# A change to a kernel

A Trainium2 kernel in raw Bass for eight cores. Each change is traced through the code before it is run; then its result is given, and at the end why.

## The inputs

From the reference program:

~~~python
kernel_name = 'mk_seq_postln_d2_jaxref_1024_09e852'
~~~

The reference program's inputs, by name, type and shape, before any split over the cores:

~~~text
L0_attn_x: float32 [8, 2048, 1024]
L0_attn_wq: float32 [1024, 256]
L0_attn_bq: float32 [256]
L0_attn_wqc: float32 [256, 896]
L0_attn_bqc: float32 [896]
L0_attn_wqr: float32 [1024, 128]
L0_attn_bqr: float32 [128]
L0_attn_wkv: float32 [1024, 256]
L0_attn_bkv: float32 [256]
L0_attn_wkr: float32 [1024, 128]
L0_attn_bkr: float32 [128]
L0_attn_wkc: float32 [256, 896]
L0_attn_bkc: float32 [896]
L0_attn_wv: float32 [256, 1024]
L0_attn_bv: float32 [1024]
L0_attn_wo: float32 [1024, 1024]
L0_attn_bo: float32 [1024]
L0_ffn_Wg: float32 [1024, 32]
L0_ffn_W1: float32 [32, 1024, 512]
L0_ffn_W2: float32 [32, 512, 1024]
L0_ffn_W3: float32 [32, 1024, 512]
L0_ffn_Ws1: float32 [1024, 1024]
L0_ffn_Ws2: float32 [1024, 1024]
L0_ffn_Ws3: float32 [1024, 1024]
L1_attn_wq: float32 [64, 1024]
L1_attn_wk: float32 [64, 1024]
L1_attn_wv: float32 [64, 1024]
L1_attn_wo: float32 [1024, 64]
L1_ffn_w_gate: int32 [3072, 1024]
L1_ffn_w_up: int32 [3072, 1024]
L1_ffn_w_down: int32 [1024, 3072]
~~~

## The kernel

This version passes the check below. Parts that the changes do not touch are left out, as marked.

~~~python
import math
import numpy as np
import ml_dtypes
import concourse.bass as bass
import concourse.mybir as mybir
from concourse.bass import IndirectOffsetOnAxis
from concourse.bass_utils import run_bass_kernel_spmd
F32 = mybir.dt.float32
BF16 = mybir.dt.bfloat16
I32 = mybir.dt.int32
U32 = mybir.dt.uint32
U8 = mybir.dt.uint8
AF = mybir.ActivationFunctionType
ALU = mybir.AluOpType
AX = mybir.AxisListType
S = 2048
D = 1024
NCH = 4
EXP = 32
CAP = 384
NBLK = EXP * 3
# ... lines 22 to 25 left out
UNITS = [(c, dd) for c in range(NCH) for dd in range(8)]
FIRST = [0]
for _c, _dd in UNITS:
    FIRST.append(FIRST[-1] + 4 * (_c + 1))
NSTEP = FIRST[-1]
STEP = []
for _u, (_c, _dd) in enumerate(UNITS):
    for _kb in range(4 * (_c + 1)):
        STEP.append((_u, _c, _dd, _kb))
# ... lines 35 to 41 stand in the diff
    + [(34, 2), (34, 3), (35, 2), (35, 3)] + [(36 + f, c) for f in range(6) for c in range(NCH)]
HSLOT = {u: i % 2 for i, u in enumerate(SWI)}
BANK = {"b0": 0, "b1": 1, "b2": 2, "b3": 3, "b4": 4, "b5": 5, "f6": 6, "f7": 7,
        "p0": 0, "p1": 2, "d4": 4, "d5": 5}
def source(p):
    if p < 2:
        return "sh", p
    if p < 34:
        e = p - 2
        return ("direct", e) if e in DIRECT else ("ex", e)
    if p < 36:
        return "sh", p - 34
    return "ffn", p - 36
def weights_ready(p):
    if source(p)[0] == "direct":
        n = 2 if 5 <= p < 36 else 6
        return [("wd", p, i) for i in range(n)]
    return [("wl", p)]
LOADED = {}
_sum = {}
for _p in range(42):
# ... lines 63 to 65 left out
    _sum[_q] = (_a + 64, _b + 32) if _kind == "direct" else (_a + 16, _b + 16)
    LOADED[_p] = ("w13_" + _q,) + _sum[_q] + ("w2_" + _q,)
# ... lines 68 to 87 stand in the diff
        put(end + 2, ("LN", u, 0))
        put(end + 2, ("EV", u, 0))
        put(end + 2, ("LN", u, 1))
# ... lines 91 to 97 stand in the diff
        end = NSTEP + 9 if c == 2 else FIRST[8 * (c + 2)] - 4
        for i, it in enumerate(items):
            put(begin + (end - begin) * i / len(items), it)
            if it == ("op", 7, 1):
                put(begin + (end - begin) * i / len(items), ("ly", 3))
    return extra
# ... lines 104 to 125 stand in the diff
            seq.append(("S", g))
        if 2 <= g < NSTEP + 2:
            seq.append(("X", g - 2))
        if g == NSTEP + 1:
# ... lines 130 to 137 stand in the diff
    for i, (p, c) in enumerate(units):
        for m in range(4):
            swi.append(("gu", p, c, m))
            if i:
                q, b = units[i - 1]
# ... lines 143 to 149 stand in the diff
                swi += rest
                rest = []
                swi.append(("lt", 3))
# ... lines 153 to 163 stand in the diff
                    seq += weights_ready(4)
            elif m < 3:
                seq += [("ed", e - 1, 2 * m), ("ed", e - 1, 2 * m + 1), ("sc", 3 * (e - 1) + m)]
# ... lines 167 to 174 stand in the diff
                seq += [("wd", e + 3, 2 * m + 2), ("wd", e + 3, 2 * m + 3)]
    units = SWI[36:40]
    for i, (p, c) in enumerate(units):
        for m in range(4):
            seq.append(("gu", p, c, m))
            if i == 0:
                if m < 3:
                    seq += [("ed", 31, 2 * m), ("ed", 31, 2 * m + 1), ("sc", 93 + m)]
                    if m == 2:
                        seq.append(("wl", 36))
# ... lines 185 to 241 left out
class SelfSem:
# ... lines 243 to 246 left out
    def mark(self, instr):
        self.n += 1
        return instr.then_inc(self.handle, 1)
    def wait(self):
        self.eng.wait_ge(self.handle, self.n)
class Kern:
    def __init__(self):
# ... lines 254 to 257 left out
        self.taken = {}
# ... lines 259 to 282 left out
        self.xn1 = dmid("xn1", [S, D], BF16)
        self.x1d = dmid("x1d", [16, 128, 1024], BF16)
        self.slots = dmid("slots", [128 * NBLK, 4], I32)
        self.pairs = dmid("pairs", [4 * S, D], BF16)
# ... lines 287 to 289 left out
        self.psum = nc.alloc_psum_tensor("psum", [128, 4096], F32).ap()
        self.bA = sb("bA_s", [128, 6], F32)
        self.bqc = sb("bqc_s", [128, 7], F32)
        self.bkc = sb("bkc_s", [128, 7], F32)
# ... lines 294 to 296 left out
        self.identb = sb("identb_s", [128, 128], BF16)
        self.identf = sb("identf_s", [128, 128], F32)
        self.sel = sb("sel_s", [128, 64], BF16)
# ... lines 300 to 303 left out
        self.nrm8 = sb("nrm8", [8, 16], F32)
        self.nr = sb("nr", [8, 8], F32)
        self.diag8 = sb("diag8", [8, 8], F32)
# ... lines 307 to 325 left out
    def memory(self):
# ... lines 327 to 333 left out
        self.xt = [h(23552 + 8192 * i, 4096).rearrange("p (k n) -> p k n", k=8) for i in range(2)]
        self.lat = {"kv": h(39936, 1024).rearrange("p (k n) -> p k n", k=2),
                    "q": h(41984, 1024).rearrange("p (k n) -> p k n", k=2)}
        self.bv_b = f(44032, 1024)
# ... lines 338 to 341 left out
        self.rope = {"q": f(180224, 512), "k": f(182272, 512)}
# ... lines 343 to 349 stand in the diff
        self.xb = [h(194560 + 2048 * i, 1024) for i in range(2)]
# ... lines 351 to 356 left out
        self.ones8 = f(205824, 128)[0:8, :]
# ... lines 358 to 362 left out
        self.w13 = [w.rearrange("p (g k n) -> p g k n", g=2, k=8) for w in self.w13f]
# ... lines 364 to 371 stand in the diff
        self.xb2 = [h(192512 + 2048 * i, 1024) for i in range(2)]
# ... lines 373 to 383 left out
    def bank(self, slot, n=1):
        b = BANK[slot]
        return self.psum[:, b * 512:(b + n) * 512]
    def take(self, slot, key):
        n = self.taken.get(slot, 0)
        self.taken[slot] = n + 1
        self.filled[key] = (slot, n + 1)
        return n, self["free_" + slot], self["full_" + slot]
# ... lines 392 to 395 left out
    def use(self, key):
        slot, n = self.filled[key]
        return self["full_" + slot], n, self["free_" + slot], slot
def swi_last(p):
    if 2 <= p < 34:
        return ("ed", p - 2, 5)
# ... lines 402 to 407 stand in the diff
        t.wait_ge(K["wA%d" % m], 16)
    if m == 0:
        t.wait_ge(K["xt%d" % (c % 2)], 32 * (c // 2 + 1))
    slot = "b%d" % ((28 * c + m) % 6)
    n, free, full = K.take(slot, ("A", c, m))
# ... lines 413 to 415 left out
        mm = t.matmul(K.bank(slot), K.wA[:, m, k, :], x[:, k, :], start=(k == 0), stop=(k == 7))
    mm.then_inc(full, 1)
def pe_value(K, t, c, j):
    tt, hf = j // 2, j % 2
# ... lines 420 to 422 left out
        full, n, evacuated, slot = K.use(("A", c, 1))
        t.wait_ge(evacuated, n)
    slot = "b%d" % ((28 * c + 6 + j) % 6)
    n, free, full = K.take(slot, ("V", c, j))
# ... lines 427 to 429 left out
        mm = t.matmul(K.bank(slot), K.lat["kv"][:, k, tt * 128:(tt + 1) * 128],
                      K.wv[:, k, hf * 512:(hf + 1) * 512], start=(k == 0), stop=(k == 1))
    mm.then_inc(full, 1)
def pe_content(K, t, c, i):
# ... lines 434 to 438 left out
    if i == 7:
        full, n, evacuated, slot = K.use(("A", c, 3))
        t.wait_ge(evacuated, n)
    slot = "b%d" % ((28 * c + 14 + i) % 6)
    n, free, full = K.take(slot, ("C", c, i))
# ... lines 444 to 446 left out
    for k in range(2):
        mm = t.matmul(K.bank(slot), K.wc[nm][:, k, m * 128:(m + 1) * 128], src[:, k, :],
# ... lines 449 to 474 stand in the diff
        for b in range(6):
            t.wait_ge(K["free_b%d" % b], K.taken["b%d" % b])
        t.wait_ge(K["g7"], 8)
    if g >= 2:
        t.wait_ge(K["exp"], g - 1)
    j = max(kb - 4 * c, 0)
    ps = K.psum[:, (g % 2) * 1024:(g % 2 + 1) * 1024].rearrange("p (i n) -> p i n", i=2)
    for i in range(2):
        po = 64 * i
        mm = t.matmul(ps[:, i, 128 * j:512],
# ... lines 485 to 515 stand in the diff
        mm = t.matmul(K.bank(slot), K.q[:, c, k, r * 128:(r + 1) * 128],
# ... lines 517 to 523 stand in the diff
        t.wait_ge(K["yn1"], tt + 1)
    for j in range(4):
        k = 4 * hf + j
        mm = t.transpose(K.bank(slot)[:, j * 128:(j + 1) * 128], K.y[:, tt, k * 128:(k + 1) * 128],
# ... lines 528 to 534 stand in the diff
        f, m, evacuated, s = K.use(("tp", tt, hf))
        t.wait_ge(evacuated, m)
    for k in range(8):
        mm = t.matmul(K.bank(slot)[:, 0:32], K.xtf[:, k, :], K.wg[:, k * 32:(k + 1) * 32],
# ... lines 539 to 549 stand in the diff
        mm = t.matmul(o, K.allone, K.mrun, start=False, stop=True)
    mm.then_inc(full, 1)
def act_proj(K, a, c, m):
# ... lines 553 to 564 stand in the diff
    nm, m = ("k", i) if i < 7 else ("q", i - 7)
    full, n, free, slot = K.use(("C", c, i))
    a.wait_ge(full, n)
    dst = K.k[:, c, m, :] if nm == "k" else K.q[:, c, m, :]
    b = K.bkc if nm == "k" else K.bqc
    a.activation(dst, K.bank(slot), AF.Gelu, bias=b[:, m:m + 1]).then_inc(free, 1)
def act_rope_gelu(K, a, c):
    a.wait_ge(K["roped"], 2 * c + 2)
    a.activation(K.q[:, c, 7, :], K.rope["q"], AF.Gelu).then_inc(K["g7"], 1)
    a.activation(K.k[:, c, 7, :], K.rope["k"], AF.Gelu).then_inc(K["g7"], 1)
def act_exp(K, a, g):
    u, c, dd, kb = STEP[g]
    a.wait_ge(K["score"], g + 1)
    if dd == 0 and kb == 0:
        full, n, copied, slot = K.use(("B", c))
        a.wait_ge(copied, n)
    if g >= 3:
        a.wait_ge(K["ctx"], g - 2)
    j = max(kb - 4 * c, 0)
    ps = K.psum[:, (g % 2) * 1024:(g % 2 + 1) * 1024].rearrange("p (i n) -> p i n", i=2)
    a.activation(K.E[g % 3][:, :, 128 * j:512], ps[:, :, 128 * j:512], AF.Exp,
                 bias=K.negmb[:, c * 8 + dd:c * 8 + dd + 1], scale=0.125).then_inc(K["exp"], 1)
def act_recip(K, a, u, i):
    rb = K.rb[u % 2]
    if i == 0:
# ... lines 590 to 599 stand in the diff
def act_route(K, a, c):
# ... lines 601 to 603 left out
def rsqrt(K, v, own, x, half, r, a):
    bits = r.bitcast(I32)
    v.tensor_scalar(half, x, -0.5, None, ALU.mult)
    own.mark(v.tensor_scalar(bits, x.bitcast(I32), 1, None, ALU.arith_shift_right))
    own.wait()
    own.mark(v.tensor_scalar(bits, bits, -1.0, RSQRT_MAGIC, ALU.mult, ALU.add))
    own.wait()
    for _ in range(3):
        own.mark(v.tensor_tensor(a, r, r, ALU.mult))
        own.wait()
        own.mark(v.tensor_tensor(a, a, half, ALU.mult))
        own.wait()
        own.mark(v.scalar_tensor_tensor(r, a, 1.5, r, ALU.add, ALU.mult))
        own.wait()
def dve_value(K, v, c, j):
# ... lines 619 to 625 stand in the diff
                    K.bv_b[:, hf * 512:(hf + 1) * 512].rearrange("p (d i n) -> p d i n", d=4, i=2),
                    ALU.add).then_inc(free, 1)
def dve_rope(K, v, own, c):
    for i, nm in enumerate("qk"):
# ... lines 630 to 633 left out
        v.tensor_tensor(r, r, K.sin[c % 2], ALU.mult)
        own.mark(v.tensor_tensor(x, x, K.cos[c % 2], ALU.mult))
        own.wait()
        v.tensor_tensor(x, x, r, ALU.add).then_inc(K["roped"], 1)
def dve_square(K, v, c, i):
    dd = i % 8
    if dd < 7:
        full, n, free, slot = K.use(("C", c, dd + (7 if i < 8 else 0)))
# ... lines 642 to 663 stand in the diff
        own.mark(v.tensor_copy(K.nr[:, 2:3], K.nrm8[:, 4:5]))
    own.wait()
    own.mark(v.tensor_tensor(K.nr[:, 3:4], K.nrm8[:, c:c + 1], K.nr[:, 2:3], ALU.mult))
    own.wait()
    own.mark(v.tensor_scalar(K.nr[:, 3:4], K.nr[:, 3:4], 1e-20, None, ALU.max))
    own.wait()
    rsqrt(K, v, own, K.nr[:, 3:4], K.nr[:, 4:5], K.nr[:, 5:6], K.nr[:, 6:7])
    own.mark(v.tensor_scalar(K.nr[:, 5:6], K.nr[:, 5:6], K.nr[:, 3:4], -0.125, ALU.mult, ALU.mult))
    own.wait()
    v.tensor_scalar(K.diag8, K.ident8, K.nr[:, 5:6], None, ALU.mult).then_inc(K["diag"], 1)
def dve_negmb(K, v, c):
    full, n, free, slot = K.use(("B", c))
    v.wait_ge(full, n)
    v.tensor_copy(K.negmb[:, c * 8:(c + 1) * 8], K.bank(slot)[:, 0:8]).then_inc(free, 1)
def dve_mask(K, v, g):
    u, c, dd, kb = STEP[g]
    j = kb - 4 * c
    e = K.E[g % 3][:, :, 128 * j:128 * j + 128]
    v.wait_ge(K["exp"], g + 1)
    v.tensor_tensor(e, e, K.tri.rearrange("p (i n) -> p i n", i=2), ALU.mult).then_inc(K["msk"], 1)
def dve_evac(K, v, u, i):
    cx, p = K.cx[u % 2], 64 * i
    if i:
        v.wait_ge(K["ctx"], FIRST[u + 1])
        if u >= 2:
# ... lines 689 to 695 stand in the diff
    v.wait_ge(K["cxe"], 2 * u + 2)
    v.tensor_tensor(K.q[:, c, dd, :], K.cx[u % 2], K.rb[u % 2], ALU.mult).then_inc(K["nrm"], 1)
# ... lines 698 to 703 left out
    full, n, free, slot = K.use(("op", tt, hf))
# ... lines 705 to 711 left out
def dve_stats(K, v, own, norm, c, lo, hi):
# ... lines 713 to 719 left out
    own.wait()
    mean = mv[:, lo:hi, 0:1].rearrange("p t o -> p (t o)")
    own.mark(v.tensor_scalar(col(56), mv[:, lo:hi, 1:2].rearrange("p t o -> p (t o)"), LNEPS, None, ALU.add))
    own.wait()
    rsqrt(K, v, own, col(56), col(60), col(68), col(64))
    v.scalar_tensor_tensor(col(72), mean, -1.0, col(68), ALU.mult, ALU.mult).then_inc(K["rstd%d" % norm], 1)
# ... lines 726 to 728 left out
def dve_norm1_row(K, v, tt):
# ... lines 730 to 733 left out
    v.tensor_scalar(K.xb[tt % 2], K.y[:, tt, :], rstd, shift, ALU.mult, ALU.add).then_inc(K["xb1"], 1)
def dve_norm1_y(K, v, tt):
# ... lines 736 to 738 left out
    v.tensor_scalar(y, y, rstd, shift, ALU.mult, ALU.add).then_inc(K["yn1"], 1)
def dve_transpose32(K, v, tt, hf):
    full, n, free, slot = K.use(("tp", tt, hf))
# ... lines 742 to 749 left out
    for hf in range(2):
        full, n, free, slot = K.use(("tp", tt, hf))
# ... lines 752 to 756 left out
    full, n, free, slot = K.use(("rt", tt))
    v.wait_ge(full, n)
    v.tensor_copy(K.lgc[:, (tt % 4) * 32:(tt % 4) * 32 + 32], K.bank(slot)[:, 0:32]).then_inc(free, 1)
def dve_choose(K, v, own, c):
    for r in range(4):
        full, n, free, slot = K.use(("rt", 4 * c + r))
# ... lines 763 to 766 left out
    own.wait()
# ... lines 768 to 776 left out
    v.tensor_tensor(K.t4.rearrange("p (t r) -> p t r", t=4), m3[:, :, 0:4],
                    m3[:, :, 0:1].broadcast_to([128, 4, 4]), ALU.subtract).then_inc(K["rsub"], 1)
    own.wait()
    own.mark(v.tensor_copy(K.ixf.rearrange("p (t r) -> p t r", t=4),
                           K.ix8.rearrange("p (t e) -> p t e", t=4)[:, :, 0:4]))
    own.wait()
# ... lines 783 to 786 left out
    own.wait()
    own.mark(v.reduce_sum(K.tmp[:, 0:128].rearrange("p (t e) -> p t e", t=4),
                          K.oh.rearrange("p (t r e) -> p t e r", t=4, r=4), axis=AX.X))
    own.wait()
    v.tensor_copy(K.M, K.tmp[:, 0:128]).then_inc(K["M"], 1)
def dve_slots(K, v, own, c):
    full, n, free, slot = K.use(("pf", c))
    v.wait_ge(full, n)
    pr = K.bank(slot)[:, 0:128].rearrange("p (t o e) -> p t o e", t=4, o=1)
    v.tensor_tensor(K.tmp.rearrange("p (t r e) -> p t r e", t=4, r=4),
                    K.oh.rearrange("p (t r e) -> p t r e", t=4, r=4),
                    pr.broadcast_to([128, 4, 4, 32]), ALU.mult).then_inc(free, 1)
# ... lines 799 to 804 left out
    own.wait()
# ... lines 806 to 809 left out
    own.wait()
    own.mark(v.scalar_tensor_tensor(K.jj, K.pos, 256.0, K.jj, ALU.is_ge, ALU.add))
    own.mark(v.scalar_tensor_tensor(K.rk, K.pos, float(NBLK), K.rk, ALU.mult, ALU.add))
    own.wait()
    own.mark(v.scalar_tensor_tensor(K.rk, K.ixf, 3.0, K.rk, ALU.mult, ALU.add))
    own.wait()
    own.mark(v.scalar_tensor_tensor(K.rk, K.jj, float(1 - 128 * NBLK), K.rk, ALU.mult, ALU.add))
    own.wait()
# ... lines 818 to 821 left out
    own.wait()
    own.mark(v.reciprocal(K.se, K.se))
    own.wait()
    pw = K.payload.bitcast(F32).rearrange("p (t r w) -> p t r w", t=16, r=4)
    v.tensor_tensor(pw[:, 4 * c:4 * c + 4, :, 2:3].rearrange("p t r o -> p t (r o)"),
                    K.t4.rearrange("p (t r) -> p t r", t=4),
                    K.se.rearrange("p (t o) -> p t o", o=1).broadcast_to([128, 4, 4]),
                    ALU.mult).then_inc(K["slot"], 1)
# ... lines 830 to 839 left out
    slot = "p%d" % (m % 2)
    n, free, full = K.take(slot, ("gu", p, c, m))
# ... lines 842 to 851 left out
    r, hf = j // 2, j % 2
    if j == 0:
        t.wait_ge(K[LOADED[p][3]], LOADED[p][2])
        full, n, multiplied, slot = K.use(("gu", p, c, 2))
        t.wait_ge(multiplied, n)
        full, n, multiplied, slot = K.use(("gu", p, c, 3))
        t.wait_ge(multiplied, n)
    slot = "d%d" % (4 + hf)
    n, free, full = K.take(slot, ("dn", p, c, j))
# ... lines 861 to 863 left out
        mm = t.matmul(K.bank(slot), hb[:, k, r * 128:(r + 1) * 128],
                      K.w2[s][:, k, hf * 512:(hf + 1) * 512], start=(k == 0), stop=(k == 3))
# ... lines 866 to 874 left out
    slot = "p%d" % (m % 2)
    n, free, full = K.take(slot, ("eg", e, m))
# ... lines 877 to 883 left out
def pe_expert_down(K, t, e, j):
    s, hb = (e + 2) % 3, K.h[HSLOT[e + 2, None]]
    r, hf = j // 2, j % 2
    if j == 0:
        t.wait_ge(K[LOADED[e + 2][3]], LOADED[e + 2][2])
        full, n, multiplied, slot = K.use(("eg", e, 2))
        t.wait_ge(multiplied, n)
        full, n, multiplied, slot = K.use(("eg", e, 3))
        t.wait_ge(multiplied, n)
    slot = "d%d" % (4 + hf)
    n, free, full = K.take(slot, ("ed", e, j))
    t.wait_ge(free, n)
    for k in range(4):
        mm = t.matmul(K.bank(slot), hb[:, k, r * 128:(r + 1) * 128],
                      K.w2[s][:, k, hf * 512:(hf + 1) * 512], start=(k == 0), stop=(k == 3))
    mm.then_inc(full, 1)
def pe_rows(K, t, b):
# ... lines 901 to 910 stand in the diff
    n, free, full = K.take(slot, ("cb", tt, hf))
    t.wait_ge(free, n)
    t.wait_ge(K["yr%d" % (i % 3)], 16 * (i // 3 + 1))
    for r in range(4):
        mm = t.matmul(K.bank(slot), K.identb, K.yr[i % 3][:, r, :], start=(r == 0), stop=(r == 3))
    mm.then_inc(full, 1)
def pe_rows_back(K, t, tt, norm):
    slot = fslot(tt)
    n, free, full = K.take(slot, ("t%d" % norm, tt))
# ... lines 920 to 922 left out
        mm = t.transpose(K.bank(slot).bitcast(BF16)[:, k * 128:(k + 1) * 128],
                         K.xb2[tt % 2][:, k * 128:(k + 1) * 128], K.identb)
    mm.then_inc(full, 1)
def pe_keyval(K, t, tt):
    slot = fslot(tt)
    n, free, full = K.take(slot, ("kv", tt))
# ... lines 929 to 934 left out
        mm = t.matmul(K.bank(slot)[:, 0:128], K.xT[:, tt, k, :], K.l1wkv[:, k, :],
                      start=(k == 0), stop=(k == 7))
    mm.then_inc(full, 1)
def pe_query(K, t, c):
    slot = "d%d" % (4 + c % 2)
    n, free, full = K.take(slot, ("Q", c))
    t.wait_ge(free, n)
    for tt in (4 * c + 2, 4 * c + 3):
# ... lines 943 to 946 left out
        mm = t.matmul(o, K.l1wq[:, k, :], K.xT[:, 4 * c:4 * c + 4, k, :], start=(k == 0), stop=(k == 7))
    mm.then_inc(full, 1)
def pe_energy(K, t):
    n, free, full = K.take("p0", ("en",))
    t.wait_ge(free, n)
    for tt in (14, 15):
        f, m, evacuated, s = K.use(("kv", tt))
        t.wait_ge(evacuated, m)
    for tt in range(16):
        mm = t.matmul(K.bank("p0")[0:64, 0:64], K.kv[:, tt, 0:64], K.kv[:, tt, 64:128],
                      start=(tt == 0), stop=(tt == 15))
    mm.then_inc(full, 1)
def pe_linear_context(K, t, c):
    slot = fslot(c)
    n, free, full = K.take(slot, ("cx", c))
# ... lines 962 to 968 left out
    slot = "d%d" % (4 + hf)
    n, free, full = K.take(slot, ("ou", tt, hf))
# ... lines 971 to 976 left out
    full, n, free, slot = K.use(("gu", p, c, m))
# ... lines 978 to 981 left out
    full, n, free, slot = K.use(("eg", e, m))
# ... lines 983 to 985 left out
def act_rows(K, a, b):
    full, n, free, slot = K.use(("tr", b))
# ... lines 988 to 990 left out
def act_expert_down(K, a, e, j):
# ... lines 992 to 994 left out
    full, n, free, slot = K.use(("ed", e, j))
    a.wait_ge(full, n)
# ... lines 997 to 1005 stand in the diff
    a.wait_ge(K["row%d" % norm], tt + 1)
    y = K.y[:, tt, :]
    a.activation(y, y, AF.Identity, bias=shift, scale=rstd).then_inc(K["yn%d" % norm], 1)
def act_rows_back(K, a, tt, norm):
    full, n, free, slot = K.use(("t%d" % norm, tt))
# ... lines 1011 to 1014 left out
    full, n, free, slot = K.use(("Q", c))
# ... lines 1016 to 1019 left out
    full, n, free, slot = K.use(("cx", c))
    a.wait_ge(full, n)
    a.copy(K.l1c[:, c, :], K.bank(slot)[0:64, :]).then_inc(free, 1)
def act_final(K, a, tt):
# ... lines 1024 to 1026 left out
    a.activation(y, y, AF.Identity, bias=shift, scale=rstd).then_inc(K["outa"], 1)
def silu_count(u, m):
    return 4 * SWI.index(u) + m + 1
def dve_up(K, v, p, c, m):
    full, n, free, slot = K.use(("gu", p, c, m))
    v.wait_ge(K["silu"], silu_count((p, c), m))
    hb = K.h[HSLOT[p, c]][:, m, :]
    v.tensor_tensor(hb, hb, K.bank(slot, 2)[:, 512:1024], ALU.mult).then_inc(free, 1)
def dve_down(K, v, p, c, j):
    full, n, free, slot = K.use(("dn", p, c, j))
    tt, hf = 4 * c + j // 2, j % 2
# ... lines 1038 to 1048 left out
    if p >= 36:
        v.scalar_tensor_tensor(y, K.bank(slot), INVQ * INVQ, y, ALU.mult, ALU.add).then_inc(free, 1)
# ... lines 1051 to 1059 left out
def dve_expert_up(K, v, e, m):
    full, n, free, slot = K.use(("eg", e, m))
    v.wait_ge(K["silu"], silu_count((e + 2, None), m))
    hb = K.h[HSLOT[e + 2, None]][:, m, 0:CAP]
    v.tensor_tensor(hb, hb, K.bank(slot, 2)[:, 512:512 + CAP], ALU.mult).then_inc(free, 1)
def dve_expert_down(K, v, e, j):
    if j % 2:
        return
# ... lines 1068 to 1079 stand in the diff
    c = tt // 4
    y = K.y[:, tt, hf * 512:(hf + 1) * 512]
# ... lines 1082 to 1094 left out
        full, n, free, slot = K.use(prior)
# ... lines 1096 to 1099 left out
    full, n, free, slot = K.use(("kv", tt))
# ... lines 1101 to 1103 left out
    full, n, free, slot = K.use(("en",))
# ... lines 1105 to 1107 left out
    full, n, free, slot = K.use(("ou", tt, hf))
# ... lines 1109 to 1119 left out
def dve_final(K, v, tt):
# ... lines 1121 to 1123 left out
    v.tensor_scalar(y, y, rstd, shift, ALU.mult, ALU.add).then_inc(K["outv"], 1)
def tensor_program(K, t):
    for it in SEQ:
        kind, at = it[0], it[1:]
# ... lines 1128 to 1161 left out
        elif kind in ("t2", "t3"):
# ... lines 1163 to 1173 left out
def scalar_program(K, a):
    for it in SEQ:
        kind, at = it[0], it[1:]
# ... lines 1177 to 1196 left out
        elif kind in ("M2", "N2"):
            act_norm_y(K, a, at[0], 2 if kind == "M2" else 3)
        elif kind in ("t2", "t3"):
# ... lines 1200 to 1202 left out
        elif kind == "cx":
# ... lines 1204 to 1206 left out
def vector_program(K, v):
    own = SelfSem(v, K["dve"])
    v.memset(K.mrun, 0.0)
    for it in SEQ:
        kind, at = it[0], it[1:]
        if kind == "V":
# ... lines 1213 to 1220 stand in the diff
            dve_negmb(K, v, *at)
        elif kind == "S":
            if STEP[at[0]][3] >= 4 * STEP[at[0]][1]:
                dve_mask(K, v, *at)
        elif kind == "EV":
# ... lines 1226 to 1232 stand in the diff
        elif kind == "MS":
            dve_stats(K, v, own, *at)
        elif kind == "L2":
# ... lines 1236 to 1246 stand in the diff
        elif kind == "R3":
            dve_slots(K, v, own, *at)
        elif kind == "gu":
# ... lines 1250 to 1270 left out
def pool_input(K, g, c):
    x = K.d["xt"][c].rearrange("p (k n) -> p k n", k=8)
    for i in range(2):
        g.dma_start(K.xt[c % 2][:, 4 * i:4 * i + 4, :],
                    x[:, 4 * i:4 * i + 4, :]).then_inc(K["xt%d" % (c % 2)], 16)
def pool_cast(K, g, k):
    if k >= 2:
        g.wait_ge(K["cast%d" % (k % 2)], 16 * (k // 2))
    kind, i = CASTS[k]
    src = K.d["wsh" if kind == "sh" else "wex"][i]
    g.dma_start(K.stage[kind][i], src, max_dma_last_dim=4096).then_inc(K["cast%d" % (k % 2)], 16)
def pool_residual(K, g, c):
    g.wait_ge(K["ly%d" % c], 16)
# ... lines 1284 to 1286 left out
def pool_slots(K, g, c):
# ... lines 1288 to 1290 left out
    for i in range(16 * c, 16 * c + 16):
        g.indirect_dma_start(K.slots, IndirectOffsetOnAxis(K.sidx[:, i:i + 1], 0),
                             K.payload[:, 4 * i:4 * i + 4], None, bounds_check=K.edge["slots"],
                             oob_is_err=False).then_inc(K["sl"], 16)
def pool_gather(K, g, b):
    if b == 0:
        g.wait_ge(K["tabs"], 16)
        g.wait_ge(K["xn0"], 128)
        g.wait_ge(K["xn1"], 128)
        for i in range(4):
# ... lines 1301 to 1318 stand in the diff
        full, n, free, slot = K.use(swi_last(p - 3))
        g.wait_ge(full, n)
    src = K.d["wex"][w][:, 2048 * i:2048 * (i + 1)]
    if i < 4:
# ... lines 1323 to 1325 left out
def pool_ffn_weights(K, g, p):
    s, (kind, w) = p % 3, source(p)
    full, n, free, slot = K.use(swi_last(p - 3))
    g.wait_ge(full, n)
# ... lines 1330 to 1337 stand in the diff
def gpsimd_program(K, g):
    K.edge = {"slots": g.to_reg(128 * NBLK - 1), "rows": g.to_reg(S - 1), "pairs": g.to_reg(4 * S - 1)}
# ... lines 1340 to 1349 left out
    for it in SEQ:
        kind, at = it[0], it[1:]
# ... lines 1352 to 1373 left out
def sync_rope_tables(K, s, c):
    s.dma_start(K.cos[c % 2], K.d["ropecos"][:, c * 512:(c + 1) * 512]).then_inc(K["cs%d" % (c % 2)], 16)
    s.dma_start(K.sin[c % 2], K.d["ropesin"][:, c * 512:(c + 1) * 512]).then_inc(K["cs%d" % (c % 2)], 16)
def sync_rotate(K, s, c, m):
    nm = "q" if m == 4 else "k"
    full, n, evacuated, slot = K.use(("A", c, m))
# ... lines 1380 to 1382 left out
def sync_rows_in(K, s, c):
    if c == 0:
        full, n, free, slot = K.use(("C", 3, 13))
# ... lines 1386 to 1390 left out
        for hf in range(2):
            full, n, free, slot = K.use(("op", 7, hf))
            s.wait_ge(full, n)
    s.dma_start(K.y[:, 4 * c:4 * c + 4, :],
                K.d["bo"].rearrange("o (t d) -> o t d", t=1).broadcast_to([128, 4, D])).then_inc(
                    K["ly%d" % c], 16)
def sync_weights(K, s, p):
    kind, w = source(p)
    if p < 2:
        s.wait_ge(K["ctx"], NSTEP)
    elif p == 2:
        for hf in range(2):
# ... lines 1403 to 1405 left out
        full, n, free, slot = K.use(swi_last(p - 3))
        s.wait_ge(full, n)
    k = CASTS.index((kind, w))
    s.wait_ge(K["cast%d" % (k % 2)], 16 * (k // 2 + 1))
    st = K.stage[kind][w]
    s.dma_start(K.w13f[p % 3], st[:, 0:8192]).then_inc(K[LOADED[p][0]], 16)
# ... lines 1412 to 1421 stand in the diff
    s.dma_start(K.tri, d["tri"]).then_inc(K["const"], 16)
    s.dma_start(K.upper, d["upper"]).then_inc(K["const"], 16)
    s.dma_start(K.allone, d["allone"]).then_inc(K["const"], 16)
    s.dma_start(K.identb, d["identb"]).then_inc(K["const"], 16)
    s.dma_start(K.identf, d["identf"]).then_inc(K["const"], 16)
# ... lines 1427 to 1433 stand in the diff
    for it in SEQ:
        kind, at = it[0], it[1:]
        if kind == "A" and at[1] >= 4:
            sync_rotate(K, s, *at)
        elif kind == "RP" and at[0] < 2:
            s.wait_ge(K["roped"], 2 * at[0] + 2)
            sync_rope_tables(K, s, at[0] + 2)
        elif kind == "ly":
            sync_rows_in(K, s, *at)
        elif kind == "L2":
            tt = at[0]
            s.wait_ge(K["xb1"], tt + 1)
            s.dma_start(K.xn1[tt * 128:(tt + 1) * 128, :], K.xb[tt % 2]).then_inc(K["xn%d" % (tt % 2)], 16)
# ... lines 1447 to 1455 left out
        elif kind == "tabs":
            s.wait_ge(K["sl"], 16 * 64)
            s.dma_start(K.tabs, K.slots.rearrange("(p b) w -> p (b w)", p=128)).then_inc(K["tabs"], 16)
        elif kind == "wl" and source(at[0])[0] in ("sh", "ex"):
            sync_weights(K, s, *at)
        elif kind == "yl":
# ... lines 1462 to 1469 stand in the diff
            s.dma_start(K.yr[i % 3],
                        K.pairs.rearrange("(p r) d -> p r d", r=4)[tt * 128:(tt + 1) * 128, :,
# ... lines 1472 to 1480 left out
    K = Kern()
# ... lines 1482 to 1498 left out
def tiles(w, k):
    return np.ascontiguousarray(w.reshape(k, 128, -1).transpose(1, 0, 2).reshape(128, -1))
def prep_shared(inputs):
# ... lines 1502 to 1529 left out
    sel = np.zeros((128, 8, 8), bf)
    for dd in range(8):
# ... lines 1532 to 1562 left out
    K = build_program()
# ... lines 1564 to 1567 left out
        m["xt"] = np.stack([tiles(np.ascontiguousarray(x[c, 512 * i:512 * (i + 1)].T), 8)
                            for i in range(NCH)])
# ... lines 1570 to 1572 left out
~~~

## The check

Each version is built for the chip and then run in the instruction-level simulator with its race detector on. The run must end, and the outputs must be finite and agree with the reference within bounds. A version can fail by a data race, a semaphore race, a deadlock, NaN or inf, wrong values, a read of memory that it has not written, or a refusal by the build. The simulator fills memory that was never written with NaN and refuses most reads of bytes that still belong to an earlier tile. The race detector takes semaphore waits and drains, with what follows from them, as order. Queue order serves between TensorE's matmuls and transposes, except in the row-tile case below; on another engine it does not order a compute instruction's write after an earlier compute instruction's read, whatever the distance. It also counts as data races, when nothing orders them, two engines on one PSUM bank and 32-partition quadrant, reads included; two matmuls from different row tiles of one tiling mode into one bank and quadrant; and two Pool instructions in which different Q7 cores both read or both write the same 16 partitions, the cores being counted from each operand's start partition. A wait on an engine's compute instruction covers its earlier compute instructions. Most reads of SBUF or PSUM bytes last written under another tensor's name are refused, padding included.

## Change 1, to the kernel above

~~~diff
--- before.py
+++ after.py
@@ -35,7 +35,7 @@
 MASKED = [0]
 for _u, _c, _dd, _kb in STEP:
     MASKED.append(MASKED[-1] + (_kb >= 4 * _c))
-DIRECT = tuple(e for e in range(EXP) if e % 2 == 1)
+DIRECT = tuple(e for e in range(EXP) if e % 4 != 3)
 STAGED = tuple(e for e in range(EXP) if e not in DIRECT)
 CASTS = [("sh", 0), ("sh", 1)] + [("ex", e) for e in STAGED]
 SWI = [(0, 0), (0, 1), (1, 0), (1, 1)] + [(2 + e, None) for e in range(EXP)] \
@@ -68,20 +68,31 @@
 def norm_one(tiles):
     a, b, c, d = tiles
     q = a // 4
-    out = [("op", a, 0), ("op", a, 1), ("op", b, 0), ("op", b, 1), ("op", c, 0), ("op", c, 1),
-           ("op", d, 0), ("op", d, 1), ("L1", q), ("L2", a), ("L3", a), ("tp", a, 0), ("L2", b),
-           ("tp", a, 1), ("L3", b), ("xt", a), ("rt", a), ("tp", b, 0), ("L2", c), ("tp", b, 1),
-           ("L3", c), ("xt", b), ("rt", b), ("tp", c, 0), ("L2", d), ("tp", c, 1), ("L3", d), ("xt", c),
-           ("rt", c), ("tp", d, 0), ("tp", d, 1), ("xt", d), ("rt", d)]
+    out = []
+    for t in tiles:
+        out += [("op", t, 0), ("oa", t, 0), ("op", t, 1), ("oa", t, 1)]
+    out += [("L1", q), ("L2", a), ("L3", a)]
+    for t in tiles:
+        out += [("tp", t, 0), ("te", t, 0), ("tp", t, 1)]
+        if t < d:
+            out.append(("L2", t + 1))
+        out += [("te", t, 1), ("xt", t), ("rt", t)]
+        if t < d:
+            out.append(("L3", t + 1))
+        out.append(("re", t))
     return out + [("R2", q), ("RX", q), ("pf", q), ("R3", q)]
 def attention_plan():
     extra = {}
     def put(pos, item):
         extra.setdefault(int(pos), []).append(item)
+    put(1, ("B", 2))
     for i in range(16):
-        put(2 + 1.6 * i, ("N", 3, i))
-    put(29, ("NM", 3))
-    put(31, ("B", 3))
+        put(1 + 1.7 * i, ("SQ", 3, i))
+        put(2 + 1.7 * i, ("N", 3, i))
+        if i % 8 == 7:
+            put(3 + 1.7 * i, ("NX", 3, i // 8))
+    put(30, ("NM", 3))
+    put(32, ("B", 3))
     for u in range(32):
         end = FIRST[u + 1] - 1
         put(end + 2, ("EV", u, 1))
@@ -91,7 +102,7 @@
         put(end + 4, ("LN", u, 2))
         put(end + 6, ("NO", u))
     for k in range(2, len(CASTS)):
-        put(15 * (k - 2) + 8, ("cast", k))
+        put(30 * (k - 2) + 20, ("cast", k))
     for c in range(3):
         items = norm_one([4 * c + t for t in range(4)])
         begin = FIRST[8 * (c + 1)] + 10
@@ -104,22 +115,34 @@
 def build_sequence():
     seq = []
     for c in range(NCH):
-        seq += [("A", c, m) for m in range(6)]
+        seq += [("A", c, m) for m in range(3)]
+        if c:
+            seq.append(("G7", c - 1))
+        seq += [("A", c, m) for m in range(3, 6)]
         if c + 2 < NCH:
             seq.append(("lx", c + 2))
         if c == 1:
             seq += [("lwo",), ("cast", 0)]
+        if c >= 2:
+            seq.append(("B", c - 2))
+        if c:
+            seq += [("SQ", c - 1, i) for i in range(3)]
         seq += [("V", c, j) for j in range(8)]
-        seq.append(("RP", c))
-        for i in range(14):
-            seq.append(("C", c, i))
-            if i == 9:
-                seq.append(("G7", c))
+        for i in range(16):
+            if c and i < 13:
+                seq.append(("SQ", c - 1, i + 3))
+            if i < 14:
+                seq.append(("C", c, i))
             if c:
                 seq.append(("N", c - 1, i))
+            if c and i == 8:
+                seq.append(("NX", c - 1, 0))
         if c:
-            seq += [("N", c - 1, 14), ("N", c - 1, 15), ("NM", c - 1), ("B", c - 1)]
-    seq += [("ly", 0), ("cast", 1), ("ly", 1), ("ly", 2)]
+            seq.append(("NX", c - 1, 1))
+        seq.append(("RP", c))
+        if c:
+            seq.append(("NM", c - 1))
+    seq += [("G7", 3), ("ly", 0), ("cast", 1), ("ly", 1), ("ly", 2)]
     extra = attention_plan()
     for g in range(NSTEP + 12):
         if g < NSTEP:
@@ -130,8 +153,8 @@
             seq += [("wl", 0), ("lt", 0), ("lt", 1), ("wl", 1)]
         seq += extra.get(g, [])
     late = norm_one([12, 13, 14, 15])
-    first = [it for it in late if it[0] in ("op", "L1")]
-    rest = [it for it in late if it[0] not in ("op", "L1")]
+    first = [it for it in late if it[0] in ("op", "oa", "L1")]
+    rest = [it for it in late if it[0] not in ("op", "oa", "L1")]
     seq += first + [("lt", 2), ("wl", 2)]
     swi = []
     units = SWI[:4]
@@ -143,7 +166,7 @@
                 swi += [("dn", q, b, 2 * m), ("dn", q, b, 2 * m + 1)]
                 if m == 3 and b == 1:
                     swi += weights_ready(q + 3)
-            take = 4
+            take = 5
             swi += rest[:take]
             del rest[:take]
             if (i, m) == (2, 0):
@@ -153,11 +176,13 @@
             if (i, m) == (2, 2):
                 swi += [("tabs",)] + [("gt", b) for b in range(4)]
             if i == 3 and m >= 1:
-                swi += [("tr", m - 1), ("gt", m + 3)]
+                swi.append(("tr", m - 1))
     seq += swi
     for e in range(EXP):
         for m in range(4):
             seq.append(("eg", e, m))
+            if (e, m) == (0, 0):
+                seq += [("gt", b) for b in range(4, 11)]
             if e == 0:
                 seq += [("dn", 1, 1, 2 * m), ("dn", 1, 1, 2 * m + 1)]
                 if m == 3:
@@ -167,8 +192,8 @@
             if e + 1 < EXP and m < 3:
                 b = 3 * (e + 1) + m
                 seq.append(("tr", b))
-                if b + 4 < NBLK:
-                    seq.append(("gt", b + 4))
+                if b + 8 < NBLK:
+                    seq.append(("gt", b + 8))
             if e and m == 2:
                 seq += weights_ready(e + 4)
             if source(e + 3)[0] == "direct" and e >= 2 and m < 2:
@@ -343,7 +368,7 @@
         self.rot = {"q": f(184320, 512), "k": f(186368, 512)}
         self.cos = [f(188416 + 4096 * i, 512) for i in range(2)]
         self.sin = [f(190464 + 4096 * i, 512) for i in range(2)]
-        self.sq = [h(198656 + 1024 * i, 512) for i in range(2)]
+        self.sq = [h(198656 + 1024 * i, 512) for i in range(4)]
         self.E = [h(180224 + 2048 * i, 1024).rearrange("p (i n) -> p i n", i=2) for i in range(3)]
         self.cx = [f(186368 + 2048 * i, 512) for i in range(2)]
         self.rb = [f(190464 + 2048 * i, 512) for i in range(2)]
@@ -364,8 +389,8 @@
         self.w2 = [w.rearrange("p (k n) -> p k n", k=4) for w in self.w2f]
         self.h = [h(172032 + 4096 * i, 2048).rearrange("p (k n) -> p k n", k=4) for i in range(2)]
         self.xe = [h(180224 + 6144 * i, 3072).rearrange("p (k n) -> p k n", k=8) for i in range(2)]
-        self.xg = [h(192512 + 2048 * i, 1024) for i in range(4)]
-        self.og = [h(200704 + 2048 * i, 1024) for i in range(2)]
+        self.xg = [h(o + 2048 * i, 1024) for o in (192512, 90112) for i in range(4)]
+        self.og = [h(o, 1024) for o in (200704, 202752, 81920, 83968, 86016, 88064)]
         self.tabs = self.at(204800, 384, I32)
         self.tabw = f(204800, 384)
         self.yr = [h(180224 + 4096 * i, 2048).rearrange("p (r n) -> p r n", r=4) for i in range(3)]
@@ -402,6 +427,11 @@
     return ("dn", p, 1 if p < 2 else 3, 7)
 def fslot(i):
     return "f6" if i % 2 == 0 else "f7"
+def norm_slot(tt, i):
+    return "f7" if tt < 12 else fslot(i)
+def context_bank(K, u, i):
+    b = 4 + (2 * u + i) % 3
+    return K.psum[:, b * 512:(b + 1) * 512]
 def pe_proj(K, t, c, m):
     x = K.xt[c % 2]
     if c == 0:
@@ -449,26 +479,27 @@
                       start=(k == 0), stop=(k == 1))
     mm.then_inc(full, 1)
 def pe_norms(K, t, c, i):
-    slot = "f6" if i < 8 else "f7"
+    slot = "f6" if i < 8 and c < 3 else "f7"
     if i % 8 == 0:
         n, free, full = K.take(slot, ("N", c, i // 8))
         if c == 0 and i == 0:
-            t.wait_ge(K["const"], 16 * 15)
+            t.wait_ge(K["const"], 16 * 11)
         if n:
             t.wait_ge(free, n)
     t.wait_ge(K["sq"], 16 * c + i + 1)
     dd = i % 8
-    mm = t.matmul(K.bank(slot)[0:8, :], K.sel[:, dd * 8:(dd + 1) * 8], K.sq[i % 2],
+    mm = t.matmul(K.bank(slot)[0:8, :], K.sel[:, dd * 8:(dd + 1) * 8], K.sq[i % 4],
                   start=(dd == 0), stop=(dd == 7))
     if dd == 7:
         mm.then_inc(K["full_" + slot], 1)
     else:
         mm.then_inc(K["sqmm"], 1)
 def pe_bound(K, t, c):
-    n, free, full = K.take("f6", ("B", c))
+    slot = "f6" if c < 2 else "f7"
+    n, free, full = K.take(slot, ("B", c))
     t.wait_ge(free, n)
     t.wait_ge(K["diag"], c + 1)
-    t.matmul(K.bank("f6")[:, 0:8], K.ones8, K.diag8, start=True, stop=True).then_inc(full, 1)
+    t.matmul(K.bank(slot)[:, 0:8], K.ones8, K.diag8, start=True, stop=True).then_inc(full, 1)
 def pe_score(K, t, g):
     u, c, dd, kb = STEP[g]
     if g == 0:
@@ -485,31 +516,38 @@
                       K.k[po:po + 64, kb // 4, dd, (kb % 4) * 128:(kb % 4 + 1) * 128],
                       K.q[po:po + 64, c, dd, 128 * j:512], start=True, stop=True)
     mm.then_inc(K["score"], 1)
+def pe_head(K, t, g, i):
+    u, c, dd, kb = STEP[g]
+    j = max(kb - 4 * c, 0)
+    return t.matmul(context_bank(K, u, i)[:, 128 * j:512], K.v[:, kb, dd, 64 * i:64 * i + 128],
+                    K.E[g % 3][:, i, 128 * j:512], start=(kb == 0), stop=(kb == 4 * c + 3))
 def pe_context(K, t, g):
     u, c, dd, kb = STEP[g]
-    nkb = 4 * (c + 1)
     if g == 0:
         t.wait_ge(K["vone"], 1)
+        t.wait_ge(K["free_f6"], K.taken["f6"])
     if kb >= 4 * c:
         t.wait_ge(K["msk"], MASKED[g + 1])
     else:
         t.wait_ge(K["exp"], g + 1)
+    if kb == 0 and u >= 2:
+        t.wait_ge(K["cxe"], 2 * u - 2)
+        t.wait_ge(K["lns"], 2 * u - 2)
+    pe_head(K, t, g, 0)
     if kb == 0 and u:
+        return
+    if kb == 1 and u:
         t.wait_ge(K["cxe"], 2 * u)
         t.wait_ge(K["lns"], 2 * u)
-    j = max(kb - 4 * c, 0)
-    e = K.E[g % 3]
-    t.matmul(K.bank("d4")[:, 128 * j:512], K.v[:, kb, dd, 0:128], e[:, 0, 128 * j:512],
-             start=(kb == 0), stop=(kb == nkb - 1))
-    t.matmul(K.bank("d5")[:, 128 * j:512], K.v[:, kb, dd, 64:192], e[:, 1, 128 * j:512],
-             start=(kb == 0), stop=(kb == nkb - 1)).then_inc(K["ctx"], 1)
+        pe_head(K, t, g - 1, 1).then_inc(K["ctx"], 1)
+    pe_head(K, t, g, 1).then_inc(K["ctx"], 1)
 def pe_outproj(K, t, tt, hf):
     c, r = tt // 4, tt % 4
     if tt == 0 and hf == 0:
         t.wait_ge(K["wo"], 16)
     if r == 0 and hf == 0:
         t.wait_ge(K["nrm"], 8 * (c + 1))
-    slot = fslot(hf)
+    slot = norm_slot(tt, hf)
     n, free, full = K.take(slot, ("op", tt, hf))
     t.wait_ge(free, n)
     for k in range(8):
@@ -517,7 +555,7 @@
                       K.wo[:, k, hf * 512:(hf + 1) * 512], start=(k == 0), stop=(k == 7))
     mm.then_inc(full, 1)
 def pe_transpose32(K, t, tt, hf):
-    slot = fslot(hf)
+    slot = norm_slot(tt, hf)
     n, free, full = K.take(slot, ("tp", tt, hf))
     t.wait_ge(free, n)
     if hf == 0:
@@ -528,7 +566,7 @@
                          K.identf)
     mm.then_inc(full, 1)
 def pe_router(K, t, tt):
-    slot = fslot(tt)
+    slot = norm_slot(tt, tt)
     n, free, full = K.take(slot, ("rt", tt))
     t.wait_ge(free, n)
     for hf in range(2):
@@ -539,11 +577,12 @@
                       start=(k == 0), stop=(k == 7))
     mm.then_inc(full, 1)
 def pe_prefix(K, t, c):
-    n, free, full = K.take("f6", ("pf", c))
+    slot = norm_slot(4 * c, 0)
+    n, free, full = K.take(slot, ("pf", c))
     t.wait_ge(free, n)
     t.wait_ge(K["M"], c + 1)
     for r in range(4):
-        o = K.bank("f6")[:, r * 32:(r + 1) * 32]
+        o = K.bank(slot)[:, r * 32:(r + 1) * 32]
         mm = t.matmul(o, K.upper, K.M[:, r * 32:(r + 1) * 32], start=True, stop=False)
         for s in range(r):
             mm = t.matmul(o, K.allone, K.M[:, s * 32:(s + 1) * 32], start=False, stop=False)
@@ -553,12 +592,14 @@
     full, n, free, slot = K.use(("A", c, m))
     a.wait_ge(full, n)
     if c == 0 and m == 0:
-        a.wait_ge(K["const"], 16 * 15)
+        a.wait_ge(K["bias"], 64)
     ps = K.bank(slot)
     if m < 4:
         dst = K.lat["kv" if m < 2 else "q"][:, m % 2, :]
         a.activation(dst, ps, AF.Gelu, bias=K.bA[:, m:m + 1]).then_inc(free, 1)
     else:
+        if c:
+            a.wait_ge(K["g7"], 2 * c)
         a.activation(K.rope["q" if m == 4 else "k"], ps, AF.Identity,
                      bias=K.bA[:, m:m + 1]).then_inc(free, 1)
 def act_content(K, a, c, i):
@@ -590,10 +631,11 @@
         a.wait_ge(K["ctx"], FIRST[u + 1])
         if u >= 2:
             a.wait_ge(K["nrm"], u - 1)
-        a.activation(rb[0:64, :], K.bank("d4")[64:128, :], AF.Ln).then_inc(K["lns"], 1)
+        a.activation(rb[0:64, :], context_bank(K, u, 0)[64:128, :], AF.Ln).then_inc(K["lns"], 1)
     elif i == 1:
+        a.wait_ge(K["ctx"], FIRST[u + 1])
         a.wait_ge(K["cxe"], 2 * u + 1)
-        a.activation(rb[64:128, :], K.bank("d5")[0:64, :], AF.Ln).then_inc(K["lns"], 1)
+        a.activation(rb[64:128, :], context_bank(K, u, 1)[0:64, :], AF.Ln).then_inc(K["lns"], 1)
     else:
         a.wait_ge(K["lns"], 2 * u + 2)
         a.activation(rb, rb, AF.Exp, scale=-1.0).then_inc(K["rcp"], 1)
@@ -619,7 +661,7 @@
     tt, hf = 4 * c + j // 2, j % 2
     full, n, free, slot = K.use(("V", c, j))
     if c == 0 and j == 0:
-        v.wait_ge(K["const"], 16 * 15)
+        v.wait_ge(K["bias"], 64)
     v.wait_ge(full, n)
     dst = K.v[:, tt, 4 * hf:4 * hf + 4, :].rearrange("p d (b n) -> p d b n", b=3)[:, :, 0:3:2, :]
     v.tensor_tensor(dst, K.bank(slot).rearrange("p (d i n) -> p d i n", d=4, i=2),
@@ -642,22 +684,22 @@
         v.wait_ge(free, n)
     else:
         v.wait_ge(K["g7"], 2 * c + 1 + i // 8)
-    freed = 16 * c + i - 2
+    freed = 16 * c + i - 4
     if freed >= 0 and freed % 8 == 7:
         full, n, free, slot = K.use(("N", freed // 16, freed % 16 // 8))
         v.wait_ge(full, n)
     elif freed >= 0:
         v.wait_ge(K["sqmm"], freed + 1 - (freed + 1) // 8)
     x = (K.q if i < 8 else K.k)[:, c, dd, :]
-    v.tensor_tensor(K.sq[i % 2], x, x, ALU.mult).then_inc(K["sq"], 1)
+    v.tensor_tensor(K.sq[i % 4], x, x, ALU.mult).then_inc(K["sq"], 1)
+def dve_norm_max(K, v, own, c, i):
+    full, n, free, slot = K.use(("N", c, i))
+    v.wait_ge(full, n)
+    v.reduce_max(K.nrm8[:, 4 * i + c:4 * i + c + 1], K.bank(slot)[0:8, :], axis=AX.X).then_inc(free, 1)
+    v.wait_ge(free, n)
 def dve_bound(K, v, own, c):
-    for i in range(2):
-        full, n, free, slot = K.use(("N", c, i))
-        v.wait_ge(full, n)
-        own.mark(v.reduce_max(K.nrm8[:, 4 * i + c:4 * i + c + 1], K.bank(slot)[0:8, :], axis=AX.X))
-        own.wait()
-        v.tensor_scalar(K.nr[:, i:i + 1], K.nrm8[:, 4 * i + c:4 * i + c + 1], 1.0, None,
-                        ALU.mult).then_inc(free, 1)
+    if c == 0:
+        v.wait_ge(K["const"], 16 * 11)
     if c:
         own.mark(v.reduce_max(K.nr[:, 2:3], K.nrm8[:, 4:4 + c + 1], axis=AX.X))
     else:
@@ -689,7 +731,7 @@
             v.wait_ge(K["nrm"], u - 1)
     else:
         v.wait_ge(K["lns"], 2 * u + 1)
-    v.tensor_copy(cx[p:p + 64, :], K.bank("d%d" % (4 + i))[p:p + 64, :]).then_inc(K["cxe"], 1)
+    v.tensor_copy(cx[p:p + 64, :], context_bank(K, u, i)[p:p + 64, :]).then_inc(K["cxe"], 1)
 def dve_norm(K, v, u):
     c, dd = UNITS[u]
     v.wait_ge(K["rcp"], u + 1)
@@ -901,10 +943,10 @@
     slot = fslot(b)
     n, free, full = K.take(slot, ("tr", b))
     t.wait_ge(free, n)
-    t.wait_ge(K["xg%d" % (b % 4)], 16 * (b // 4 + 1))
+    t.wait_ge(K["xg%d" % (b % 8)], 16 * (b // 8 + 1))
     for k in range(8):
         mm = t.transpose(K.bank(slot).bitcast(BF16)[:, k * 128:(k + 1) * 128],
-                         K.xg[b % 4][:, k * 128:(k + 1) * 128], K.identb)
+                         K.xg[b % 8][:, k * 128:(k + 1) * 128], K.identb)
     mm.then_inc(full, 1)
 def pe_combine(K, t, tt, hf):
     slot, i = fslot(hf), 2 * tt + hf
@@ -997,9 +1039,9 @@
     if b == 0:
         a.wait_ge(K["tabs"], 16)
         a.wait_ge(K["x1s"], 256)
-    if b >= 2:
-        a.wait_ge(K["sct%d" % (b % 2)], 16 * (b // 2))
-    a.activation(K.og[b % 2][:, 512:1024], K.bank(slot), AF.Copy,
+    if b >= 6:
+        a.wait_ge(K["sct%d" % (b % 6)], 16 * (b // 6))
+    a.activation(K.og[b % 6][:, 512:1024], K.bank(slot), AF.Copy,
                  scale=K.tabw[:, 4 * b + 2:4 * b + 3]).then_inc(free, 1)
 def act_norm_y(K, a, tt, norm):
     _, rstd, shift = K.stat(tt)
@@ -1068,12 +1110,12 @@
     b = 3 * e + j // 2
     full, n, free, slot = K.use(("ed", e, j))
     v.wait_ge(full, n)
-    if b >= 2:
-        v.wait_ge(K["sct%d" % (b % 2)], 16 * (b // 2))
+    if b >= 6:
+        v.wait_ge(K["sct%d" % (b % 6)], 16 * (b // 6))
     if b == 0:
         v.wait_ge(K["tabs"], 16)
         v.wait_ge(K["x1s"], 256)
-    v.tensor_scalar(K.og[b % 2][:, 0:512], K.bank(slot), K.tabw[:, 4 * b + 2:4 * b + 3], None,
+    v.tensor_scalar(K.og[b % 6][:, 0:512], K.bank(slot), K.tabw[:, 4 * b + 2:4 * b + 3], None,
                     ALU.mult).then_inc(free, 1)
 def dve_combine(K, v, tt, hf):
     full, n, free, slot = K.use(("cb", tt, hf))
@@ -1213,8 +1255,10 @@
             dve_value(K, v, *at)
         elif kind == "RP":
             dve_rope(K, v, own, *at)
-        elif kind == "N":
+        elif kind == "SQ":
             dve_square(K, v, *at)
+        elif kind == "NX":
+            dve_norm_max(K, v, own, *at)
         elif kind == "NM":
             dve_bound(K, v, own, *at)
         elif kind == "B":
@@ -1226,7 +1270,7 @@
             dve_evac(K, v, *at)
         elif kind == "NO":
             dve_norm(K, v, *at)
-        elif kind == "op":
+        elif kind == "oa":
             dve_outproj(K, v, *at)
         elif kind == "L1":
             dve_stats(K, v, own, 1, at[0], 0, 4)
@@ -1236,11 +1280,11 @@
             dve_norm1_row(K, v, *at)
         elif kind == "L3":
             dve_norm1_y(K, v, *at)
-        elif kind == "tp":
+        elif kind == "te":
             dve_transpose32(K, v, *at)
         elif kind == "xt":
             dve_row_t(K, v, *at)
-        elif kind == "rt":
+        elif kind == "re":
             dve_logits(K, v, *at)
         elif kind == "R2":
             dve_choose(K, v, own, *at)
@@ -1301,18 +1345,24 @@
             g.memset(K.xg[i], 0.0).then_inc(K["xgz"], 1)
     if b < 4:
         g.wait_ge(K["xgz"], b + 1)
-    if b >= 4:
-        full, n, free, slot = K.use(("tr", b - 4))
+    elif b < 8:
+        if b == 4:
+            full, n, free, slot = K.use(("gu", 1, 1, 3))
+            g.wait_ge(full, n)
+        g.memset(K.xg[b], 0.0).then_inc(K["xgz"], 1)
+        g.wait_ge(K["xgz"], b + 1)
+    else:
+        full, n, free, slot = K.use(("tr", b - 8))
         g.wait_ge(full, n)
-    g.indirect_dma_start(K.xg[b % 4], None, K.xn1, IndirectOffsetOnAxis(K.tabs[:, 4 * b:4 * b + 1], 0),
-                         bounds_check=K.edge["rows"], oob_is_err=False).then_inc(K["xg%d" % (b % 4)], 16)
+    g.indirect_dma_start(K.xg[b % 8], None, K.xn1, IndirectOffsetOnAxis(K.tabs[:, 4 * b:4 * b + 1], 0),
+                         bounds_check=K.edge["rows"], oob_is_err=False).then_inc(K["xg%d" % (b % 8)], 16)
 def pool_scatter(K, g, b):
     for hf in range(2):
         full, n, evacuated, slot = K.use(("ed", b // 3, 2 * (b % 3) + hf))
         g.wait_ge(evacuated, n)
     g.indirect_dma_start(K.pairs, IndirectOffsetOnAxis(K.tabs[:, 4 * b + 1:4 * b + 2], 0),
-                         K.og[b % 2], None, bounds_check=K.edge["pairs"],
-                         oob_is_err=False).then_inc(K["sct%d" % (b % 2)], 16)
+                         K.og[b % 6], None, bounds_check=K.edge["pairs"],
+                         oob_is_err=False).then_inc(K["sct%d" % (b % 6)], 16)
 def pool_weights(K, g, p, i):
     s, (kind, w) = p % 3, source(p)
     if i == 0:
@@ -1330,8 +1380,8 @@
     g.dma_start(K.w13f[s], K.d["wff"][w][:, 0:8192]).then_inc(K[LOADED[p][0]], 16)
     g.dma_start(K.w2f[s], K.d["wff"][w][:, 8192:12288]).then_inc(K[LOADED[p][3]], 16)
 def pool_linear_weights(K, g):
-    for i in range(2):
-        g.wait_ge(K["sct%d" % i], 16 * 48)
+    for i in range(6):
+        g.wait_ge(K["sct%d" % i], 16 * 16)
     g.dma_start(K.l1wq, K.d["l1wq"].rearrange("p (k n) -> p k n", k=8)).then_inc(K["l1w"], 16)
     g.dma_start(K.l1wkv, K.d["l1wkv"].rearrange("p (k n) -> p k n", k=8)).then_inc(K["l1w"], 16)
     g.dma_start(K.l1wo, K.d["l1wo"]).then_inc(K["l1w"], 16)
@@ -1412,10 +1462,11 @@
     s.dma_start(K.w2f[p % 3], st[:, 8192:12288]).then_inc(K[LOADED[p][3]], 16)
 def sync_program(K, s):
     d = K.d
-    s.dma_start(K.bA, d["bA"]).then_inc(K["const"], 16)
-    s.dma_start(K.bqc, d["bqc"]).then_inc(K["const"], 16)
-    s.dma_start(K.bkc, d["bkc"]).then_inc(K["const"], 16)
-    s.dma_start(K.bv_b, d["bv"].broadcast_to([128, D])).then_inc(K["const"], 16)
+    s.dma_start(K.bA, d["bA"]).then_inc(K["bias"], 16)
+    s.dma_start(K.bqc, d["bqc"]).then_inc(K["bias"], 16)
+    s.dma_start(K.bkc, d["bkc"]).then_inc(K["bias"], 16)
+    s.dma_start(K.bv_b, d["bv"].broadcast_to([128, D])).then_inc(K["bias"], 16)
+    sync_rope_tables(K, s, 0)
     s.dma_start(K.sel, d["sel"]).then_inc(K["const"], 16)
     s.dma_start(K.ones8, d["ones8"]).then_inc(K["const"], 16)
     s.dma_start(K.ident8, d["ident8"]).then_inc(K["const"], 16)
@@ -1427,7 +1478,6 @@
     s.dma_start(K.iota32, d["iota32"]).then_inc(K["const"], 16)
     s.dma_start(K.payload, d["payload"]).then_inc(K["const"], 16)
     s.dma_start(K.wg, d["wg"]).then_inc(K["const"], 16)
-    sync_rope_tables(K, s, 0)
     sync_rope_tables(K, s, 1)
     s.dma_start(K.slots.rearrange("(p b) w -> p (b w)", p=128),
                 d["slot0"].rearrange("(p b) w -> p (b w)", p=128)).then_inc(K["sl0"], 16)
@@ -1462,8 +1512,8 @@
             tt, hf = at
             i = 2 * tt + hf
             if i == 0:
-                s.wait_ge(K["sct0"], 16 * 48)
-                s.wait_ge(K["sct1"], 16 * 48)
+                for b in range(6):
+                    s.wait_ge(K["sct%d" % b], 16 * 16)
             if i >= 3:
                 full, n, free, slot = K.use(("cb", (i - 3) // 2, (i - 3) % 2))
                 s.wait_ge(full, n)
~~~

### Trace

1. The hunks in order:
- `DIRECT` changes from odd experts to `e % 4 != 3`; `STAGED`, `CASTS`, `source`, `weights_ready` and `LOADED` follow it.
- `norm_one` splits evacuations off as "oa", "te", "re". `attention_plan` adds "SQ" and "NX", moves B 2, and spaces casts by 30.
- `build_sequence` reorders G7, B, SQ, N, RP and the "gt" items.
- `sq` goes to 4 buffers, `xg` to 8 (four at 90112), `og` to 6 (four at 81920).
- `norm_slot` uses f7 for tt < 12; `context_bank` rotates banks 4, 5, 6.
- `pe_norms`, `pe_bound` and `pe_context` (delayed second head) change, as do the LN and EV reads.
- "const" splits into "bias" (4 DMAs) and "const".
- `dve_norm_max` is new. `sct` is taken modulo 6, `xg` semaphores modulo 8, and the end waits are 16*16.

2. `DIRECT`: direct experts are now e = 0, 1, 2, 4, 5, 6, ..., and staged ones are 3, 7, ..., 31. That makes 8 staged and 10 casts. The last cast sits at 30*7+20 = 230, below NSTEP = 8*(4+8+12+16) = 320, so every cast is issued. Expert 0 (p = 2) was staged before and is direct now. Who loads p = 2?
- The only item that names it is the literal `seq += first + [("lt", 2), ("wl", 2)]`.
- The sync program takes "wl" only under `source(at[0])[0] in ("sh", "ex")`. Now `source(2)` is ("direct", 0), so sync skips the item.

3. Could a "wd" item for p = 2 come from elsewhere?
- `weights_ready(q + 3)` with b == 1 inside the `SWI[:4]` loop has q = 0, giving p = 3.
- `weights_ready(4)` gives p = 4.
- `weights_ready(e + 4)` with e >= 1 gives p >= 5.
- The pairs `("wd", e + 3, ...)` need `e >= 2`, so p >= 5.

No ("wd", 2, i) exists. The gpsimd dispatch for "wl" is left out. The one printed Pool loader of direct pieces, `pool_weights`, starts at i == 0 with `K.use(swi_last(p - 3))`. For p = 2 that is swi_last(-1), a key ("dn", -1, 1, 7) that no PE item fills. The printed `pool_ffn_weights` has the same `swi_last(p - 3)`. No printed path therefore loads slot 2.

4. What waits on that load? `_sum[_q] = (_a + 64, _b + 32) if _kind == "direct"` makes `LOADED[2]` ask for 64 and 32. `pe_expert_down` for e = 0, j = 0 runs `t.wait_ge(K[LOADED[e + 2][3]], LOADED[e + 2][2])`. The lines of the expert gate are left out, but this printed wait is enough. Could a later load of slot 2 supply the counts? The next p with p % 3 == 2 is p = 5 (e = 3, staged). `sync_weights(5)` waits on `swi_last(2)` = ("ed", 0, 5) full, which comes after the blocked ("ed", 0, 0). For p = 8 the wait is on ("ed", 3, 5), later still. TensorE waits for a DMA that was never issued, and the later loads wait for TensorE: a deadlock. The exact naming of `_q` is left out, but slots 0 and 1 have their own loads and thresholds.

5. Remaining places. Context banks: unit u uses 4+(2u)%3 and 4+(2u+1)%3, so u = 0 takes 4, 5; u = 1 takes 6, 4; u = 2 takes 5, 6. Does u = 1's second head enter bank 4 while u = 0 is being read? It is held at kb == 1 by `cxe >= 2*u` and `lns >= 2*u`, that is 2 and 2, after both evacuations. For u = 2 the first head enters bank 5 after `2*u - 2` = 2 on both. The EV and LN reads of one bank alternate through `cxe` and `lns`.

6. Bank 6 against the f6 slot: N of c < 3 (first half) and B of c < 2 use f6, all before X 0, and `pe_context` at g == 0 waits `free_f6` against `taken`. During attention the norm items use f7 only. Late ("op", 12, 0) re-enters f6 after `nrm >= 32`, which follows every rcp, lns and cxe.

7. Squares: SQ(i+3) stands after N(i-1), with freed = i-1, so N(i-1) is already queued and no cycle forms. The `sqmm` threshold drops one per group of eight, matching the dd == 7 increments to `full`. `dve_norm_max` waits on its own `free` count before `nrm8` is read. NM and B alternate 0, 1, 2, 3, so `diag8` is rewritten only after `dve_negmb` saw the matmul finish. The fourfold `sq` ends at 202752; the neighbouring tensors there are left out.

8. G7 delay: `act_proj` for m >= 4 with c >= 1 waits `g7 >= 2*c`, so the rope buffer is overwritten only after the Gelu read completes; for c = 1 the count is exactly 2.

9. Constants: the "const" DMAs are sel, ones8, ident8, tri, upper, allone, identb, identf, iota32, payload, wg, which is 11; "bias" is 4*16 = 64. PE waits 176 at its first N, and DVE waits 176 in `dve_bound` for c == 0, before `tri` is read.

10. Gather: gt 4 waits for ("gu", 1, 1, 3), which precedes it in the sequence. gt 8 to 10 wait for tr 0 to 2, placed in unit i == 3. The later range b + 8 runs from 11 to 95. Buffers 4 to 7 are zeroed and `xgz` is waited to b + 1 before the DMA. Scatter: 96/6 = 16 per semaphore, matching `16 * 16`. The owner of 81920 to 98304 before the experts is left out.

11. Weighing: the attention and buffer changes close on their printed waits. The `DIRECT` change leaves p = 2 with no load item that any printed dispatcher accepts, while TensorE waits for its counts on every schedule. A hidden Pool branch taking ("wl", 2) through the printed loader would fail at a missing key instead. The forecast is a deadlock at expert 0.

Verdict before the run: it deadlocks (chance of passing: 5 in 100).

### Result

The version deadlocked.

~~~text
DeadlockException: Deadlock detected!
simulate(): machine quiescent with 5 timeline(s) still parked — deadlock:
  Core 0: PE waits for PL, PL waits for PE.
  Core 0: PE is stuck at I-3879 (EventSemaphore, just after kernel.py:948): w13_g2 (Sem160) is 0 and must be >= 64. PL I-19299 (DMACopy, kernel.py:1373) would add 16, but comes 88 instructions after I-19211, where PL is stuck; 29 more instructions would add to it.
  Core 0: PL is stuck at I-19211 (EventSemaphore, just before kernel.py:1357): full_f7 (Sem129) is 81 and must be >= 82. PE I-3921 (Matmult, kernel.py:948) would add 1, but comes 42 instructions after I-3879, where PE is stuck; 88 more instructions would add to it.
  Core 0: ACT is stuck at I-17920 (EventSemaphore, just before kernel.py:1026): full_p0 (Sem146) is 8 and must be >= 9. PE I-3898 (Matmult, kernel.py:923) would add 1, but comes 19 instructions after I-3879, where PE is stuck; 120 more instructions would add to it.
  Core 0: SP is stuck at I-19997 (EventSemaphore, just before kernel.py:1461): full_d5 (Sem154) is 12 and must be >= 19. PE I-3911 (Matmult, kernel.py:906) would add 1, but comes 32 instructions after I-3879, where PE is stuck; 229 more instructions would add to it.
  Core 0: DVE is stuck at I-13966 (EventSemaphore, just before kernel.py:1106): silu (Sem203) is 16 and must be >= 17. ACT I-17921 (Activation, kernel.py:1026) would add 1, but comes 1 instruction after I-17920, where ACT is stuck; 239 more instructions would add to it.
~~~

## Trying a fix

Steps 2 to 4 found this fault: expert 0 became direct, but no ("wd", 2, i) item exists. The message's w13_g2, 0 where 64 is needed, is the direct count of p = 2. Keeping expert 0 staged restores its printed ("wl", 2) load.

~~~diff
--- before.py
+++ after.py
@@ -36,5 +36,5 @@
 for _u, _c, _dd, _kb in STEP:
     MASKED.append(MASKED[-1] + (_kb >= 4 * _c))
-DIRECT = tuple(e for e in range(EXP) if e % 4 != 3)
+DIRECT = tuple(e for e in range(EXP) if e and e % 4 != 3)
 STAGED = tuple(e for e in range(EXP) if e not in DIRECT)
 CASTS = [("sh", 0), ("sh", 1)] + [("ex", e) for e in STAGED]
~~~

Sync now loads p = 2 from stage, with its cast at step 20. Nine staged experts give 11 casts, the last at 30 * 8 + 20 = 260, below 320. p = 3 and p = 4 get six pieces from weights_ready, and each later direct expert gets two plus four. The risk is a second fault in the expert phase, which never ran: the new xg and og addresses, or the scatter counts. Their printed waits look sound. Chance of passing: 81 in 100.

The patched version passed the check.

The pass confirms that staging expert 0 ends the deadlock and that the rest of the change runs; the patched version was not run on a chip. It cures the fault and gives up one direct expert: 23 stay direct, not 24. The forecast's "the expert phase, which never ran: the new xg and og addresses" is too wide: Pool had passed ("gt", 4) to ("gt", 10), of which the first four fill the new `xg` buffers.

## Why change 1 failed

The deciding rule comes from the code: a wait can end only if the increments that it counts are issued. A chip would hang too; the Trainium skill's hang-debugging page names unsatisfiable semaphore waits as a cause. In the earlier kernel expert 0 was staged, so the literal `("wl", 2)` was an item that sync accepts, and `LOADED[2]` asked for the counts of that load.

The trace in hindsight. The forecast was right. Steps 2 to 4 decided it and hold. Step 4 rested on the printed `pe_expert_down` wait because the gate lines are left out; the message shows TensorE parked earlier, likely on the gate's own wait. It also left open the naming of `_q`: the first adder reported is a Pool copy, so the staged p = 5 load likely feeds another semaphore. The left-out Pool dispatch issued no load for ("wl", 2), since the build ended and the count stayed 0. The owner of the old bytes in step 10 stays unread; the patched version passed with those buffers.

To carry over. When a change moves members between two load paths, look up every literal load item, check that the new path's dispatcher accepts it, and check that its slot-reuse wait has a valid key for the first member.
